# Cross-attention, causal self-attention and a mixture-of-experts feed-forward layer

A Trainium2 kernel in raw Bass, and a series of changes to it. Each change is traced through the code, then its result is given.

The kernel runs as a sequence of stages, each with its own block of per-engine instruction streams, and the stages hand results on through tensors such as `k.yT`, `k.ao` and `k.h2T_hi`. Many matmul operands are split into a high and a low part, and many products are summed from three passes (two in the self-attention value step). `cross_attention` and `self_attention` loop over the four batches, and `experts` loops over four pairs of experts. The tensor engine writes PSUM banks, the scalar and vector engines read them back, and the Pool engine splits weights and normalises probabilities. Semaphores order all of this. Several of them get an initial increment so that the first trip's wait for a free buffer is already met.

## The inputs

The reference program's inputs, by name, type and shape:

~~~text
x: float32 [4, 256, 128]
ctx_2048: float32 [4, 512, 256]
L0_xattn_Wq: float32 [128, 1024]
L0_xattn_Wkv: float32 [256, 2048]
L0_xattn_null_kv: float32 [2, 64]
L0_xattn_Wout: float32 [1024, 128]
L0_xattn_ln_scale: float32 [128]
L0_xattn_ln_bias: float32 [128]
L0_ffn_ln1_w: float32 [128]
L0_ffn_ln2_w: float32 [128]
L0_ffn_wq: float32 [128, 128]
L0_ffn_wk: float32 [128, 64]
L0_ffn_wv: float32 [128, 64]
L0_ffn_wo: float32 [128, 128]
L0_ffn_router_w: float32 [128, 8]
L0_ffn_w_gate: float32 [8, 128, 448]
L0_ffn_w_up: float32 [8, 128, 448]
L0_ffn_w_down: float32 [8, 448, 128]
~~~

## The kernel

This version passes the check below. Parts that the changes do not touch are left out, as marked.

~~~python
from contextlib import ExitStack
import concourse.bass as bass
from concourse import mybir
F32 = mybir.dt.float32
F32R = mybir.dt.float32r
BF16 = mybir.dt.bfloat16
U32 = mybir.dt.uint32
ALU = mybir.AluOpType
ACT = mybir.ActivationFunctionType
AX_X = mybir.AxisListType.X
P = 128
BANK = 512
B, N, D = 4, 256, 128
TOK = B * N
TT = TOK // P
QT = N // P
M, C = 512, 256
KT = M // P
CT = C // P
H, DH = 16, 64
INNER = H * DH
X_SCALE = DH ** -0.5
PROJ = 5
FH, KV, HD = 16, 8, 8
REP = FH // KV
F_SCALE = float(HD) ** -0.5
E, HID = 8, 448
HJ = 4
HP = HID // HJ
CH = TOK // BANK
MASKED = -1e30
def f(ap):
    return ap.bitcast(F32)
def in_tiles(dram):
    return dram.rearrange("b (t p) d -> p (b t) d", p=P)
# ... lines 36 to 55 left out
def load_and_split(nc, k, dram):
    with ExitStack() as ctx:
        def sb(name, shape, dt=F32):
            return ctx.enter_context(nc.sbuf_tensor(name, shape, dt))
        def sem(name):
            return ctx.enter_context(nc.semaphore(name))
# ... lines 62 to 74 left out
        pT = [ctx.enter_context(nc.psum_tensor(f"p_xnT{i}", [P, BANK], F32)) for i in range(2)]
        pS0 = ctx.enter_context(nc.psum_tensor("p_s0", [P, TT, H], F32))
        pU = ctx.enter_context(nc.psum_tensor("p_u", [H, D], F32))
# ... lines 78 to 86 left out
        def _(sp):
            sp.dma_start(k.x[:, :, :], in_tiles(dram["x"])).then_inc(x_in, 16)
            sp.dma_start(k.ident[:, :], dram["identity"]).then_inc(const_in, 16)
            for c in range(CT):
                sp.dma_start(wkv_raw[:, c, :], dram["L0_xattn_Wkv"][c * P:(c + 1) * P, :]).then_inc(wkv_in, 16)
            for half in range(2):
                sp.dma_start(wout_raw[half * DH:(half + 1) * DH, :, :],
                             dram["L0_xattn_Wout"].rearrange("(h r) d -> r h d", h=H)).then_inc(wout_in, 16)
        @block.scalar
        def _(act):
            act.dma_start(nk_row[:, :], dram["L0_xattn_null_kv"][0, :].partition_broadcast(P)).then_inc(null_in, 16)
            act.dma_start(nv_col[:, :], dram["L0_xattn_null_kv"][1, :].rearrange("(d o) -> d o", o=1)).then_inc(null_in, 16)
            for half in range(2):
                act.dma_start(wq_raw[:, :, half, :],
                              dram["L0_xattn_Wq"].rearrange("c (h d) -> c h d", h=H)).then_inc(wq_in, 16)
            act.wait_ge(norm["var"], 1)
            act.wait_ge(eps_set, 1)
            act.activation(std[:, :], mean_var[:, :, 1], ACT.Sqrt, bias=k.eps[:, 0:1]).then_inc(norm["std"], 1)
            act.wait_ge(wq_in, 32)
            act.activation(k.wq_hi[:, :, :, :], wq_raw[:, :, :, :], ACT.Copy).then_inc(wq_hi_s, 1)
            act.wait_ge(xnT_ps, 2)
            for i in range(2):
                last = act.activation(xnT[:, i * BANK:(i + 1) * BANK], pT[i][:, :], ACT.Copy)
            last.then_inc(xnT_ready, 1)
            act.wait_ge(xnT_ready, 1)
            act.activation(k.xnT_hi[:, :], xnT[:, :], ACT.Copy).then_inc(xnT_hi, 1)
            act.wait_ge(wkv_in, 32)
            act.activation(k.wkv_hi[:, :, :], wkv_raw[:, :, :], ACT.Copy).then_inc(wkv_hi_s, 1)
            act.wait_ge(wout_in, 32)
            act.activation(k.wout_hi[:, :, :], wout_raw[:, :, :], ACT.Copy).then_inc(wout_hi_s, 1)
            act.wait_ge(u_ps, 1)
            act.activation(k.u_hi[:, :], pU[:, :], ACT.Copy).then_inc(u_hi_s, 1)
        @block.gpsimd
        def _(pool):
            for i, eps in enumerate((1e-5, 1e-6, 1.0)):
                last = pool.memset(k.eps[:, i:i + 1], eps)
            last.then_inc(eps_set, 1)
            pool.memset(nv_diag[:, :, :], 0.0).then_inc(diag_zero, 1)
            pool.wait_ge(wq_hi_s, 1)
            pool.tensor_tensor(k.wq_lo[:, :, :, :], wq_raw[:, :, :, :], f(k.wq_hi[:, :, :, :]), ALU.subtract)
            pool.wait_ge(wout_hi_s, 1)
            pool.tensor_tensor(k.wout_lo[:, :, :], wout_raw[:, :, :], f(k.wout_hi[:, :, :]), ALU.subtract)
        @block.vector
        def _(dve):
            dve.wait_ge(x_in, 16)
            layer_stats(dve, norm, k.x, stats, mean_var)
            normalise(dve, norm, k.x, mean_var, std, rstd, xn).then_inc(xn_ready, 1)
            dve.wait_ge(null_in, 32)
            dve.wait_ge(diag_zero, 1)
            diagonal = nv_diag[:, :, :].rearrange("p a b -> p (a b)")[:, 0:H * H:H + 1]
            dve.tensor_copy(diagonal, nv_col[:, :].broadcast_to([DH, H])).then_inc(diag_set, 1)
            dve.wait_ge(wq_in, 32)
            dve.tensor_tensor(nk_wq[:, :, :], wq_raw[:, :, 0, :], nk_row[:, :].unsqueeze(1).broadcast_to([P, H, DH]),
                              ALU.mult).then_inc(w0_mul, 1)
            dve.wait_ge(w0_mul, 1)
            dve.tensor_reduce(w0[:, :], nk_wq[:, :, :], AX_X, ALU.add).then_inc(w0_ready, 1)
            dve.wait_ge(xnT_hi, 1)
            dve.tensor_tensor(k.xnT_lo[:, :], xnT[:, :], f(k.xnT_hi[:, :]), ALU.subtract)
            dve.wait_ge(s0_ps, 1)
            dve.tensor_scalar(k.s0n[:, :, :], pS0[:, :, :], -X_SCALE, None, ALU.mult)
            dve.wait_ge(wkv_hi_s, 1)
            dve.tensor_tensor(k.wkv_lo[:, :, :], wkv_raw[:, :, :], f(k.wkv_hi[:, :, :]), ALU.subtract)
            dve.wait_ge(u_hi_s, 1)
            dve.tensor_tensor(k.u_lo[:, :], pU[:, :], f(k.u_hi[:, :]), ALU.subtract)
        @block.tensor
        def _(pe):
            pe.wait_ge(xn_ready, 1)
            pe.wait_ge(const_in, 16)
            for t in range(TT):
                last = pe.transpose(pT[t // 4][:, (t % 4) * P:(t % 4 + 1) * P], xn[:, t, :], k.ident[:, :])
                if t % 4 == 3:
                    last.then_inc(xnT_ps, 1)
            pe.wait_ge(w0_ready, 1)
            pe.wait_ge(xnT_ready, 1)
            for t in range(TT):
                last = pe.matmul(pS0[:, t, :], xnT[:, t * P:(t + 1) * P], w0[:, :], start=True, stop=True)
            last.then_inc(s0_ps, 1)
            pe.wait_ge(diag_set, 1)
            pe.wait_ge(wout_in, 32)
            for h in range(H):
                last = pe.matmul(pU[:, :], nv_diag[:, h, :], wout_raw[0:DH, h, :], start=h == 0, stop=h == H - 1)
            last.then_inc(u_ps, 1)
def cross_attention(nc, k, dram):
    with ExitStack() as ctx:
        def sb(name, shape, dt=F32):
            return ctx.enter_context(nc.sbuf_tensor(name, shape, dt))
        def sem(name):
            return ctx.enter_context(nc.semaphore(name))
        def bank(name):
            return ctx.enter_context(nc.psum_tensor(name, [P, BANK], F32))
# ... lines 177 to 199 left out
        o_ps, o_hi_s, o_lo_s, wout_ps = sem("o_ps"), sem("o_hi_s"), sem("o_lo_s"), sem("wout_ps")
        p0_ps, p0_hi_s, p0_lo_s, y_ps, y_out = (sem(n) for n in ("p0_ps", "p0_hi_s", "p0_lo_s", "y_ps", "y_out"))
        UNITS = CT + H // 2 + 2 * KT
        block = ctx.enter_context(nc.Block())
        @block.sync
        def _(sp):
            context = dram["ctx_2048"].rearrange("b (t p) c -> p b t c", p=P)
            sp.dma_start(ctx_raw[:, :, :], context[:, 0, :, :]).then_inc(ctx_in, 16)
            with sp.Fori(1, B) as b:
                sp.wait_ge(proj_ps, b * UNITS - (UNITS - CT))
                sp.dma_start(ctx_raw[:, :, :], context[:, b, :, :]).then_inc(ctx_in, 16)
        @block.tensor
        def _(pe):
            with pe.Fori(0, B) as b:
                pe.wait_ge(y_out, b + 1)
                pe.wait_ge(ctx_in, (b + 1) * 16)
                for c in range(CT):
                    for t in range(KT):
                        last = pe.transpose(banks[c][:, t * P:(t + 1) * P], ctx_raw[:, t, c * P:(c + 1) * P],
                                            k.ident[:, :])
                    last.then_inc(proj_ps, 1)
                last = None
                pe.wait_ge(proj_lo, b * UNITS + CT)
                for u in range(CT, UNITS):
# ... lines 224 to 227 left out
                    for c in range(CT):
                        for x, w in ((cT_hi, k.wkv_hi), (cT_lo, k.wkv_hi), (cT_hi, k.wkv_lo)):
                            if u < CT + H // 2:
                                pair = u - CT
                                last = pe.matmul(out, w[:, c, pair * P:(pair + 1) * P], x[:, c, :],
                                                 start=i == 0, stop=i == 3 * CT - 1)
                            else:
                                t, half = divmod(u - CT - H // 2, 2)
                                last = pe.matmul(out, x[:, c, t * P:(t + 1) * P],
# ... lines 237 to 297 left out
                for t in range(QT):
                    last = pe.transpose(q_bank[0:H, t * P:(t + 1) * P], p0[:, t, :], k.ident[:, :])
                last.then_inc(p0_ps, 1)
                pe.wait_ge(p0_lo_s, b + 1)
                for i, (w, x) in enumerate(((k.u_hi, p0T_hi), (k.u_hi, p0T_lo), (k.u_lo, p0T_hi))):
                    last = pe.matmul(y_bank[:, 0:N], w[:, :], x[:, :], start=False, stop=i == 2)
                last.then_inc(y_ps, 1)
        @block.scalar
        def _(act):
            act.sem_inc(y_out, 1)
            with act.Fori(0, B) as b:
                for c in range(CT):
                    act.wait_ge(proj_ps, b * UNITS + c + 1)
                    act.activation(cT_hi[:, c, :], banks[c][:, :], ACT.Copy).then_inc(proj_hi, 1)
                for u in range(CT, UNITS):
                    src = banks[u % PROJ]
                    act.wait_ge(proj_ps, b * UNITS + u + 1)
                    if u < CT + H // 2:
                        h = 2 * (u - CT)
                        act.activation(keys[0:DH, h, :], src[0:DH, :], ACT.Copy)
                        last = act.activation(keys[DH:P, h + 1, :], src[DH:P, :], ACT.Copy)
                    else:
                        t, half = divmod(u - CT - H // 2, 2)
                        last = act.activation(vals[:, t, half * (H // 2):(half + 1) * (H // 2), 0:DH],
# ... lines 322 to 361 left out
                act.wait_ge(y_ps, b + 1)
                act.activation(k.yT[:, bass.ts(b, N)], y_bank[:, 0:N], ACT.Copy).then_inc(y_out, 1)
        @block.vector
        def _(dve):
            with dve.Fori(0, B) as b:
# ... lines 367 to 389 left out
                def maxima(h):
# ... lines 391 to 396 left out
                    dve.scalar_tensor_tensor(bias[:, h, :], neg_max[:, h, :], X_SCALE, s0b[:, :, h],
                                             ALU.mult, ALU.min).then_inc(bias_s, 1)
                    dve.wait_ge(bias_s, b * H + h + 1)
                    dve.tensor_tensor(d0[:, h, :], bias[:, h, :], s0b[:, :, h], ALU.subtract).then_inc(d0_s, 1)
# ... lines 401 to 433 left out
        def _(pool):
            with pool.Fori(0, B) as b:
                for h in range(H):
                    pool.wait_ge(p_exp, b * H * QT + QT * (h + 1))
                    pool.wait_ge(e0_s, b * H + h + 1)
                    pool.tensor_tensor(total[:, h, :], row_sum[:, h, :], e0[:, h, :], ALU.add).then_inc(total_s, 1)
                    if h >= 2:
                        pool.wait_ge(t_ps, b * 2 * H + 2 * (h - 1))
                    pool.wait_ge(rinv_s, b * H + h + 1)
                    pool.tensor_tensor(p0[:, :, h], e0[:, h, :], rinv[:, h, :], ALU.mult).then_inc(p0_s, 1)
                    for t in range(QT):
                        pool.tensor_scalar(p_norm[:, h % 2, t, :], p_raw[:, t, :], rinv[:, h, t:t + 1], 1.0,
                                           ALU.mult, ALU.mult).then_inc(p_norm_s, 1)
def stage_helpers(nc, ctx):
    def sb(name, shape, dt=F32):
        return ctx.enter_context(nc.sbuf_tensor(name, shape, dt))
    def sem(name):
        return ctx.enter_context(nc.semaphore(name))
    def bank(name, shape=(P, BANK)):
        return ctx.enter_context(nc.psum_tensor(name, list(shape), F32))
# ... lines 454 to 458 left out
def residual_and_projections(nc, k, dram):
    with ExitStack() as ctx:
# ... lines 461 to 481 left out
        def _(sp):
            sp.dma_start(scale_row[:, :], dram["L0_xattn_ln_scale"].partition_broadcast(P)).then_inc(rows_in, 16)
            sp.dma_start(bias_row[:, :], dram["L0_xattn_ln_bias"].partition_broadcast(P)).then_inc(rows_in, 16)
            sp.dma_start(ln1_row[:, :], dram["L0_ffn_ln1_w"].partition_broadcast(P)).then_inc(rows_in, 16)
            at = 0
            for name, heads in (("L0_ffn_wq", FH), ("L0_ffn_wk", KV), ("L0_ffn_wv", KV)):
                sp.dma_start(wqkv[:, at:at + heads, :], dram[name].rearrange("c (h d) -> c h d", d=HD)).then_inc(w_in, 16)
                at += heads
            for table, name in ((cos, "rope_cos"), (sin, "rope_sin")):
                sp.dma_start(table[:, :, :], dram[name].rearrange("(t p) d -> p t d", p=P)).then_inc(rope_in, 16)
        @block.gpsimd
        def _(pool):
            pool.wait_ge(rows_in, 48)
            pool.tensor_tensor(x_bias[:, :, :], k.x[:, :, :], over_tiles(bias_row), ALU.add).then_inc(x_bias_s, 1)
        @block.scalar
        def _(act):
            act.wait_ge(y_var, 1)
            act.activation(std[:, :], mean_var[:, :, 1], ACT.Sqrt, bias=k.eps[:, 1:2]).then_inc(y_std, 1)
            act.wait_ge(x1_var, 1)
            act.activation(std[:, :], mean_var[:, :, 1], ACT.Sqrt, bias=k.eps[:, 0:1]).then_inc(x1_std, 1)
            act.wait_ge(sq_s, 1)
            act.activation(rms[:, :], sum_sq[:, :], ACT.Sqrt, bias=k.eps[:, 1:2], scale=1.0 / D).then_inc(rms_s, 1)
            for i in range(2):
                act.wait_ge(hT_ps, i + 1)
                act.activation(hT[:, i * BANK:(i + 1) * BANK], pH[i][:, :], ACT.Copy).then_inc(hT_s, 1)
            for i in range(4):
                act.wait_ge(qkv_ps, i + 1)
                act.activation(qkv[:, 2 * i:2 * i + 2, :, :], pQ[i][:, :, :, :], ACT.Copy).then_inc(qkv_s, 1)
        @block.tensor
        def _(pe):
            for t in range(TT):
                last = pe.transpose(pY[t // 4][:, t % 4, :], k.yT[:, t * P:(t + 1) * P], k.ident[:, :])
            last.then_inc(y_ps, 1)
            pe.wait_ge(h_s, 1)
            for t in range(TT):
                last = pe.transpose(pH[t // 4][:, (t % 4) * P:(t % 4 + 1) * P], h[:, t, :], k.ident[:, :])
                if t % 4 == 3:
                    last.then_inc(hT_ps, 1)
            pe.wait_ge(w_in, 48)
            for t in range(TT):
                if t % 4 == 0:
                    pe.wait_ge(hT_s, t // 4 + 1)
                last = pe.matmul(pQ[t // 2][:, t % 2, :, :], hT[:, t * P:(t + 1) * P], wqkv[:, :, :], start=True, stop=True)
                if t % 2:
                    last.then_inc(qkv_ps, 1)
        @block.vector
        def _(dve):
            count = [0]
            def link(ins):
                count[0] += 1
                ins.then_inc(step, 1)
                dve.wait_ge(step, count[0])
            def stats_of(tile):
                for t in range(TT):
                    last = dve.bn_stats(stats[:, t, :], tile(t))
# ... lines 537 to 539 left out
                return last
            def normalised(dst, tile):
                link(dve.reciprocal(rstd[:, :], std[:, :]))
                for t in range(TT):
# ... lines 544 to 561 left out
            link(dve.tensor_tensor(sq[:, :, :], k.z[:, :, :], over_width(rrms), ALU.mult))
            dve.tensor_tensor(h[:, :, :], sq[:, :, :], over_tiles(ln1_row), ALU.mult).then_inc(h_s, 1)
            dve.wait_ge(qkv_s, 4)
            dve.wait_ge(rope_in, 32)
            NQK = FH + KV
# ... lines 567 to 581 left out
def self_attention(nc, k, dram):
    with ExitStack() as ctx:
        sb, sem, bank = stage_helpers(nc, ctx)
        STACK = 4 * HD
        GROUPS = FH * STACK // P
# ... lines 587 to 598 left out
        banks = [bank(f"bank4_{i}") for i in range(8)]
        s_bank, t_bank, o_bank, g_bank = banks[0:4], banks[4:6], banks[6], banks[7]
        mask_in, consts_s = sem("mask_in"), sem("consts_s")
        hi_s, lo_s, qkT_ps, qT_s, kT_s = (sem(n) for n in ("hi4_s", "lo4_s", "qkT_ps", "qT_s", "kT_s"))
        s_ps, max_s, p_exp, t_ps, t_hi_s, t_lo_s, o_ps, o_s, g_ps, rinv_s, sum_s, ao_s = (
            sem(f"{n}4") for n in ("s_ps", "max_s", "p_exp", "t_ps", "t_hi_s", "t_lo_s", "o_ps", "o_s", "g_ps",
                                   "rinv_s", "sum_s", "ao_s"))
        block = ctx.enter_context(nc.Block())
        def keys1(ap):
# ... lines 608 to 610 left out
        def key_heads(b):
            return k.rk[:, bass.ts(b, QT), :, :].rearrange("p t g d -> p (t g) d").unsqueeze(2)\
                .broadcast_to([P, QT * KV, REP, HD])
        @block.sync
        def _(sp):
            sp.dma_start(mask_f[:, :], dram["causal"]).then_inc(mask_in, 16)
        @block.tensor
        def _(pe):
            pe.wait_ge(consts_s, 2)
            pe.sem_inc(g_ps, 1)
            with pe.Fori(0, B) as b:
                pe.wait_ge(ao_s, b + 1)
                pe.wait_ge(lo_s, (b + 1) * 3)
                for src, dst in ((q_quad, 0), (k_quad, 2)):
                    for g in range(GROUPS):
                        for t in range(QT):
                            last = pe.transpose(banks[dst + g // 2][:, (g % 2) * N + t * P:(g % 2) * N + (t + 1) * P],
                                                f(src[:, t, 4 * g:4 * g + 4, :, :]).rearrange("p h a d -> p (h a d)"),
                                                k.ident[:, :])
                    last.then_inc(qkT_ps, 1)
                def scores(p):
# ... lines 632 to 645 left out
                def transpose_probs(p):
# ... lines 647 to 649 left out
                    for j in range(REP):
                        for t in range(QT):
                            pe.transpose(t_bank[0][:, j * N + t * P:j * N + (t + 1) * P], p_raw[:, p % 2, j, t, 0:P], k.ident[:, :])
                        last = pe.transpose(t_bank[1][:, j * P:(j + 1) * P], p_raw[:, p % 2, j, 1, P:2 * P], k.ident[:, :])
                    last.then_inc(t_ps, 1)
                def weighted_values(p):
                    pe.wait_ge(t_lo_s, b * KV + p + 1)
                    if p >= 1:
                        pe.wait_ge(o_s, b * KV + p)
                    for i, x in enumerate((pT_hi, pT_lo)):
                        pe.matmul(o_bank[0:2 * HD, :], v_pair[:, 0, p, :, :].rearrange("p a d -> p (a d)"),
                                  x[:, p % 2, 0:KEYS0], start=i == 0, stop=False)
                    for i, x in enumerate((pT_hi, pT_lo)):
                        last = pe.matmul(keys1(o_bank[0:2 * HD, :]), v_pair[:, 1, p, :, :].rearrange("p a d -> p (a d)"),
                                         x[:, p % 2, KEYS0:], start=False, stop=i == 1)
                    last.then_inc(o_ps, 1)
                for p in range(-1, KV + 1):
                    if p + 1 < KV:
                        scores(p + 1)
                    if 0 <= p - 1:
                        weighted_values(p - 1)
                    if 0 <= p < KV:
                        transpose_probs(p)
                pe.wait_ge(o_s, (b + 1) * KV)
                for p in range(KV):
                    for j in range(REP):
                        for t in range(QT):
                            at = (t * FH + REP * p + j) * 2 * HD
                            tile = oT[:, p, j, t * P:(t + 1) * P]
                            if p + j + t == 0:
                                pe.matmul(g_bank[:, at:at + 2 * HD], tile, k.ident[0:2 * HD, 0:2 * HD], start=True, stop=True)
                            else:
                                last = pe.transpose(g_bank[:, at:at + 2 * HD], tile, k.ident[0:2 * HD, 0:2 * HD])
                last.then_inc(g_ps, 1)
        @block.scalar
        def _(act):
            act.wait_ge(mask_in, 16)
            act.activation(mask[:, :], mask_f[:, :], ACT.Copy).then_inc(consts_s, 1)
            act.activation(ident_b[:, :], k.ident[:, :], ACT.Copy).then_inc(consts_s, 1)
            with act.Fori(0, B) as b:
                act.wait_ge(g_ps, b + 1)
                tiles = bass.ts(b, QT)
                for a in (0, 2):
                    act.activation(q_quad[:, :, :, a, :], k.rq[:, tiles, :, :], ACT.Copy, scale=F_SCALE)
                for a in (0, 1):
                    act.activation(key_slot(a), key_heads(b), ACT.Copy)
                act.activation(v_pair[:, :, :, 0, :], k.v[:, tiles, :, :], ACT.Copy).then_inc(hi_s, 1)
                act.wait_ge(qkT_ps, b * 2 + 1)
                for i in range(2):
                    last = act.activation(qT[:, 2 * i:2 * i + 2, :], banks[i][:, :].rearrange("p (g n) -> p g n", g=2), ACT.Copy)
                last.then_inc(qT_s, 1)
                def exponentials(p):
                    act.wait_ge(max_s, b * KV + p + 1)
                    if p >= 2:
                        act.wait_ge(t_ps, b * KV + p - 1)
                    for j in range(REP):
                        for t in range(QT):
                            n = (t + 1) * P
                            last = act.activation(p_raw[:, p % 2, j, t, 0:n], s_bank[(p % 2) * REP + j][:, t * N:t * N + n], ACT.Exp,
                                                  bias=neg_max[:, REP * p + j, t:t + 1],
                                                  accum_out=row_sum[:, t, REP * p + j:REP * p + j + 1])
                    last.then_inc(p_exp, 1)
                def probs_head(p):
                    act.wait_ge(t_ps, b * KV + p + 1)
                    if p >= 2:
                        act.wait_ge(o_ps, b * KV + p - 1)
                    act.activation(pT_hi[:, p % 2, 0:KEYS0], t_bank[0][:, :], ACT.Copy)
                    act.activation(pT_hi[:, p % 2, KEYS0:], t_bank[1][:, 0:KEYS1], ACT.Copy).then_inc(t_hi_s, 1)
                for p in range(-1, KV + 1):
                    if p + 1 < KV:
                        exponentials(p + 1)
                    if 0 <= p - 1:
                        act.wait_ge(o_ps, b * KV + p)
                        act.activation(oT[:, p - 1, :, :].rearrange("p j n -> p (j n)"), o_bank[0:2 * HD, :], ACT.Copy)\
                            .then_inc(o_s, 1)
                    if 0 <= p < KV:
                        probs_head(p)
        @block.vector
        def _(dve):
            dve.sem_inc(ao_s, 1)
            with dve.Fori(0, B) as b:
                tiles = bass.ts(b, QT)
                dve.wait_ge(hi_s, b + 1)
                for a in (1, 3):
                    last = dve.scalar_tensor_tensor(q_quad[:, :, :, a, :].rearrange("p t h d -> p (t h) d"),
                                                    k.rq[:, tiles, :, :].rearrange("p t h d -> p (t h) d"), F_SCALE,
                                                    f(q_quad[:, :, :, 0, :]).rearrange("p t h d -> p (t h) d"),
                                                    ALU.mult, ALU.subtract)
                last.then_inc(lo_s, 1)
                for a in (2, 3):
                    last = dve.tensor_tensor(key_slot(a), key_heads(b), f(key_slot(0)), ALU.subtract)
                last.then_inc(lo_s, 1)
                dve.tensor_tensor(v_pair[:, :, :, 1, :], k.v[:, tiles, :, :], f(v_pair[:, :, :, 0, :]), ALU.subtract).then_inc(lo_s, 1)
                dve.wait_ge(qkT_ps, b * 2 + 2)
                for i in range(2):
                    last = dve.tensor_copy(kT[:, 2 * i:2 * i + 2, :], banks[2 + i][:, :].rearrange("p (g n) -> p g n", g=2))
                last.then_inc(kT_s, 1)
                def maxima(p):
                    dve.wait_ge(s_ps, b * KV + p + 1)
                    for j in range(REP):
                        last = dve.tensor_reduce(neg_max[:, REP * p + j, :], s_bank[(p % 2) * REP + j][:, :].rearrange("p (t n) -> p t n", t=QT),
                                                 AX_X, ALU.max, negate=True)
                    last.then_inc(max_s, 1)
                def probs_tail(p):
                    dve.wait_ge(t_hi_s, b * KV + p + 1)
                    if p >= 2:
                        dve.wait_ge(o_ps, b * KV + p - 1)
                    dve.tensor_tensor(pT_lo[:, p % 2, 0:KEYS0], t_bank[0][:, :], f(pT_hi[:, p % 2, 0:KEYS0]), ALU.subtract)
                    dve.tensor_tensor(pT_lo[:, p % 2, KEYS0:], t_bank[1][:, 0:KEYS1], f(pT_hi[:, p % 2, KEYS0:]), ALU.subtract)\
                        .then_inc(t_lo_s, 1)
                for p in range(-1, KV + 1):
                    if p + 1 < KV:
                        maxima(p + 1)
                    if 0 <= p < KV:
                        probs_tail(p)
                dve.reciprocal(rinv[:, :, :], row_sum[:, :, :]).then_inc(rinv_s, 1)
                dve.wait_ge(g_ps, b + 2)
                dve.tensor_reduce(ao_sum[:, :, :, :].rearrange("p t h d -> p (t h) d"),
                                  g_bank[:, :].rearrange("p (g a d) -> p g d a", a=2, d=HD), AX_X, ALU.add).then_inc(sum_s, 1)
                dve.wait_ge(rinv_s, b + 1)
                dve.wait_ge(sum_s, b + 1)
                dve.tensor_tensor(k.ao[:, tiles, :, :].rearrange("p t h d -> p (t h) d"), ao_sum[:, :, :, :].rearrange("p t h d -> p (t h) d"),
                                  rinv[:, :, :].rearrange("p t h -> p (t h)").unsqueeze(2).broadcast_to([P, QT * FH, HD]),
                                  ALU.mult).then_inc(ao_s, 1)
def route(nc, k, dram):
    with ExitStack() as ctx:
# ... lines 776 to 793 left out
        def _(sp):
            sp.dma_start(wo[:, :], dram["L0_ffn_wo"]).then_inc(w_in, 16)
            sp.dma_start(router[:, :], dram["L0_ffn_router_w"]).then_inc(w_in, 16)
            sp.dma_start(ln2_row[:, :], dram["L0_ffn_ln2_w"].partition_broadcast(P)).then_inc(w_in, 16)
            sp.dma_start(iota[:, :], dram["expert_ids"].partition_broadcast(P)).then_inc(w_in, 16)
        @block.tensor
        def _(pe):
            for t in range(TT):
                last = pe.transpose(pT[t // 4][:, (t % 4) * P:(t % 4 + 1) * P],
                                    k.ao[:, t, :, :].rearrange("p h d -> p (h d)"), k.ident[:, :])
            last.then_inc(aoT_ps, 1)
            pe.wait_ge(w_in, 64)
            pe.wait_ge(aoT_s, 1)
            for t in range(TT):
                last = pe.matmul(pA[t // 4][:, t % 4, :], aoT[:, t * P:(t + 1) * P], wo[:, :], start=True, stop=True)
            last.then_inc(att_ps, 1)
            pe.wait_ge(h2_s, 1)
            for t in range(TT):
                last = pe.transpose(pH[t // 4][:, (t % 4) * P:(t % 4 + 1) * P], h2[:, t, :], k.ident[:, :])
            last.then_inc(h2T_ps, 1)
            pe.wait_ge(h2T_s, 1)
            for t in range(TT):
                last = pe.matmul(pL[:, t, :], h2T[:, t * P:(t + 1) * P], router[:, :], start=True, stop=True)
            last.then_inc(logit_ps, 1)
        @block.scalar
        def _(act):
            act.wait_ge(aoT_ps, 1)
            for i in range(2):
                last = act.activation(aoT[:, i * BANK:(i + 1) * BANK], pT[i][:, :], ACT.Copy)
            last.then_inc(aoT_s, 1)
            act.wait_ge(sq_s, 1)
            act.activation(rms[:, :], sum_sq[:, :], ACT.Sqrt, bias=k.eps[:, 1:2], scale=1.0 / D).then_inc(rms_s, 1)
            act.wait_ge(h2T_ps, 1)
            for i in range(2):
                last = act.activation(h2T[:, i * BANK:(i + 1) * BANK], pH[i][:, :], ACT.Copy)
            last.then_inc(h2T_s, 1)
            for i in range(2):
                last = act.activation(k.h2T_hi[:, i * BANK:(i + 1) * BANK], pH[i][:, :], ACT.Copy)
            last.then_inc(h2T_hi_s, 1)
            act.wait_ge(shifted_s, 1)
            act.activation(expd[:, :, :], logits[:, :, :], ACT.Exp).then_inc(exp_s, 1)
        @block.gpsimd
        def _(pool):
            pool.wait_ge(x2_s, 1)
            pool.tensor_tensor(k.x12[:, :, :], k.x1[:, :, :], k.x2[:, :, :], ALU.add)
        @block.vector
        def _(dve):
# ... lines 841 to 856 left out
            dve.wait_ge(w_in, 64)
            dve.tensor_tensor(h2[:, :, :], sq[:, :, :], over_tiles(ln2_row), ALU.mult).then_inc(h2_s, 1)
            dve.wait_ge(h2T_hi_s, 1)
            for i in range(2):
# ... lines 861 to 885 left out
def experts(nc, k, dram):
    with ExitStack() as ctx:
# ... lines 888 to 904 left out
        PAIRS = E // 2
        U = CH * HJ
        block = ctx.enter_context(nc.Block())
        def fetch(sp, e, i):
            sp.dma_start(gu_raw[:, i, 0, :], dram["L0_ffn_w_gate"][e, :, :]).then_inc(raw_in[i], 16)
            sp.dma_start(gu_raw[:, i, 1, :], dram["L0_ffn_w_up"][e, :, :]).then_inc(raw_in[i], 16)
            sp.dma_start(dn_raw[:, i, :, :], dram["L0_ffn_w_down"][e, :, :].rearrange("(j r) d -> r j d", j=HJ))\
                .then_inc(raw_in[i], 16)
        @block.sync
        def _(sp):
            for i in range(2):
                fetch(sp, i, i)
            with sp.Fori(1, PAIRS) as g:
                for i in range(2):
                    sp.wait_ge(split_s, g * 2 + i - 1)
                    fetch(sp, g * 2 + i, i)
        @block.gpsimd
        def _(pool):
            def split(i, nth, free):
                pool.wait_ge(raw_in[i], nth)
                if free is not None:
                    pool.wait_ge(down_ps, free)
                pool.tensor_tensor(dn_hi[:, i, :, :], dn_raw[:, i, :, :],
                                   k.eps[0:HP, 2:3].unsqueeze(2).broadcast_to([HP, HJ, D]), ALU.mult)
                pool.tensor_scalar(gu_hi[:, i, :, :], gu_raw[:, i, :, :], 1.0, 1.0, ALU.mult, ALU.mult).then_inc(hi_made, 1)
            def tails(i, made):
                pool.wait_ge(hi_made, made)
                pool.tensor_tensor(gu_lo[:, i, :, :], gu_raw[:, i, :, :], f(gu_hi[:, i, :, :]), ALU.subtract)
                pool.tensor_tensor(dn_lo[:, i, :, :], dn_raw[:, i, :, :], f(dn_hi[:, i, :, :]), ALU.subtract).then_inc(split_s, 1)
            for i in range(2):
                split(i, 48, None)
                tails(i, i + 1)
            with pool.Fori(1, PAIRS) as g:
                for i in range(2):
                    split(i, (g + 1) * 48, (g * 2 + i - 1) * U)
                    tails(i, g * 2 + i + 1)
        @block.tensor
        def _(pe):
            pe.sem_inc(w_ps, CH)
            with pe.Fori(0, PAIRS) as g:
                def weight_rows(i):
                    pe.wait_ge(wcol_s, g + 1)
                    pe.wait_ge(w_s, (g * 2 + i + 1) * CH)
                    for c in range(CH):
                        for t in range(4):
                            last = pe.transpose(w_bank[c][:, t * P:(t + 1) * P],
                                                wcol[:, i, 4 * c + t:4 * c + t + 1].broadcast_to([P, P]), k.ident[:, :])
                        last.then_inc(w_ps, 1)
                def gate_up(n):
                    i, (c, j) = n // U, divmod(n % U, HJ)
                    if n >= 2:
                        pe.wait_ge(mul_s, g * 2 * U + n - 1)
                    for which, out in ((0, g_bank[n % 2]), (1, u_bank[n % 2])):
                        for m, (w, x) in enumerate(((gu_hi, k.h2T_hi), (gu_hi, k.h2T_lo), (gu_lo, k.h2T_hi))):
                            last = pe.matmul(out[0:HP, :], w[:, i, which, j * HP:(j + 1) * HP],
                                             x[:, c * BANK:(c + 1) * BANK], start=m == 0, stop=m == 2)
                    last.then_inc(gu_ps, 1)
                def down(n):
                    i, (c, j) = n // U, divmod(n % U, HJ)
                    pe.wait_ge(a_lo_s, g * 2 * U + n + 1)
                    if j == 0 and i == 1:
                        pe.wait_ge(part_s, g * 2 * CH + c + 1)
                    for m, (w, x) in enumerate(((dn_hi, act_hi), (dn_hi, act_lo), (dn_lo, act_hi))):
                        last = pe.matmul(d_bank[c][:, :], w[:, i, j, :], x[:, n % 2, :],
                                         start=j == 0 and m == 0, stop=j == HJ - 1 and m == 2)
                    last.then_inc(down_ps, 1)
                pe.wait_ge(acc_s, (g + 1) * 2 * CH)
                for n in range(2 * U + 2):
                    if n < 2 * U:
                        if n % U == 0:
                            pe.wait_ge(split_s, g * 2 + n // U + 1)
                            weight_rows(n // U)
                        gate_up(n)
                    if n >= 2:
                        down(n - 2)
        @block.scalar
        def _(act):
            act.sem_inc(w_s, CH)
            with act.Fori(0, PAIRS) as g:
                def silu(n):
                    act.wait_ge(gu_ps, g * 2 * U + n + 1)
                    if n >= 2:
                        act.wait_ge(mul_s, g * 2 * U + n - 1)
                    act.activation(gate[:, n % 2, :], g_bank[n % 2][0:HP, :], ACT.Silu).then_inc(silu_s, 1)
                def head(n):
                    act.wait_ge(mul_s, g * 2 * U + n + 1)
                    if n >= 2:
                        act.wait_ge(down_ps, g * 2 * U + n - 1)
                    act.activation(act_hi[:, n % 2, :], act_f[:, n % 2, :], ACT.Copy).then_inc(a_hi_s, 1)
                for n in range(2 * U + 1):
                    if n < 2 * U:
                        if n % U == 0:
                            for c in range(CH):
                                act.wait_ge(w_ps, (g * 2 + n // U + 1) * CH + c + 1)
                                act.activation(wide[:, n // U, c * BANK:(c + 1) * BANK], w_bank[c][:, :], ACT.Copy).then_inc(w_s, 1)
                        silu(n)
                    if n >= 1:
                        head(n - 1)
        @block.vector
        def _(dve):
            dve.sem_inc(acc_s, 2 * CH)
            with dve.Fori(0, PAIRS) as g:
                dve.wait_ge(w_ps, (g * 2 + 1) * CH)
                dve.tensor_copy(wcol[:, :, :], k.weights[:, :, bass.ts(g, 2)].rearrange("p t e -> p e t")).then_inc(wcol_s, 1)
                def product(n):
                    if n >= 2:
                        dve.wait_ge(a_lo_s, g * 2 * U + n - 1)
                    dve.wait_ge(silu_s, g * 2 * U + n + 1)
                    dve.tensor_tensor(act_f[:, n % 2, :], u_bank[n % 2][0:HP, :], gate[:, n % 2, :], ALU.mult).then_inc(mul_s, 1)
                def tail(n):
                    dve.wait_ge(a_hi_s, g * 2 * U + n + 1)
                    dve.tensor_tensor(act_lo[:, n % 2, :], act_f[:, n % 2, :], f(act_hi[:, n % 2, :]), ALU.subtract).then_inc(a_lo_s, 1)
                def accumulate(i, c):
                    at = g * 2 * CH + i * CH + c + 1
                    cols = slice(c * BANK, (c + 1) * BANK)
                    dve.wait_ge(down_ps, g * 2 * U + i * U + (c + 1) * HJ)
                    dve.wait_ge(w_s, at + CH)
                    dve.tensor_tensor(part[:, c, :], d_bank[c][:, :], wide[:, i, cols], ALU.mult).then_inc(part_s, 1)
                    dve.wait_ge(part_s, at)
                    dve.tensor_tensor(k.moeT[:, cols], k.moeT[:, cols], part[:, c, :], ALU.add).then_inc(acc_s, 1)
                for n in range(2 * U + 3):
                    if n < 2 * U:
                        product(n)
                    if 1 <= n <= 2 * U:
                        tail(n - 1)
                    if n >= HJ + 2 and (n - 2) % HJ == 0:
                        accumulate(*divmod((n - 2) // HJ - 1, CH))
def write_out(nc, k, out):
    with ExitStack() as ctx:
# ... lines 1034 to 1039 left out
        def _(pe):
            for t in range(TT):
                last = pe.transpose(pM[t // 4][:, t % 4, :], k.moeT[:, t * P:(t + 1) * P], k.ident[:, :])
                if t % 4 == 3:
                    last.then_inc(moe_ps, 1)
        @block.vector
        def _(dve):
            for i in range(2):
                dve.wait_ge(moe_ps, i + 1)
                dve.tensor_tensor(res[:, 4 * i:4 * i + 4, :], k.x12[:, 4 * i:4 * i + 4, :], pM[i][:, :, :], ALU.add).then_inc(res_s, 1)
        @block.sync
        def _(sp):
            for i in range(2):
                sp.wait_ge(res_s, i + 1)
                sp.dma_start(in_tiles(out)[:, 4 * i:4 * i + 4, :], res[:, 4 * i:4 * i + 4, :]).then_inc(out_s, 16)
            sp.wait_ge(out_s, 32)
def build(nc, dram, out):
    k = Kernel()
    with ExitStack() as ctx:
        def sb(name, shape, dt=F32):
            return ctx.enter_context(nc.sbuf_tensor(name, shape, dt))
        k.x, k.ident, k.eps = sb("x", [P, TT, D]), sb("ident", [P, P]), sb("eps", [P, 3])
        k.yT = sb("yT", [P, TOK])
        with ExitStack() as own:
            def sw(name, shape, dt=F32R):
                return own.enter_context(nc.sbuf_tensor(name, shape, dt))
            k.wq_hi, k.wq_lo = (sw(f"wq_{s}", [P, H, 2, DH]) for s in ("hi", "lo"))
            k.wkv_hi, k.wkv_lo = (sw(f"wkv_{s}", [P, CT, 2 * INNER]) for s in ("hi", "lo"))
            k.wout_hi, k.wout_lo = (sw(f"wout_{s}", [P, H, D]) for s in ("hi", "lo"))
            k.xnT_hi, k.xnT_lo = (sw(f"xnT_{s}", [P, TOK]) for s in ("hi", "lo"))
            k.u_hi, k.u_lo = (sw(f"u_{s}", [H, D]) for s in ("hi", "lo"))
# ... lines 1071 to 1073 left out
        k.x1, k.x2, k.x12, k.z = (sb(n, [P, TT, D]) for n in ("x1", "x2", "x12", "z"))
        k.rq, k.rk, k.v = sb("rq", [P, TT, FH, HD]), sb("rk", [P, TT, KV, HD]), sb("v", [P, TT, KV, HD])
        k.ao = sb("ao", [P, TT, FH, HD])
        k.h2T_hi, k.h2T_lo = sb("h2T_hi", [P, TOK], F32R), sb("h2T_lo", [P, TOK], F32R)
        k.weights, k.moeT = sb("weights", [P, TT, E]), sb("moeT", [P, TOK])
# ... lines 1079 to 1096 left out
def kernel(**inputs):
# ... lines 1098 to 1102 left out
    dram = {name: nc.dram_tensor(f"in_{name}", a.shape, mybir.dt.from_np(a.dtype), kind="ExternalInput").ap()
            for name, a in arrays.items()}
    out = nc.dram_tensor("out", (B, N, D), F32, kind="ExternalOutput").ap()
# ... lines 1106 to 1109 left out
~~~

## The check

Each version is built for the chip and then run in the instruction-level simulator with its race detector on. The run must end, and the outputs must be finite and agree with the reference within bounds. A version can fail by a data race (a PSUM bank conflict among them), a semaphore race, a deadlock, NaN or inf, wrong values, a read of memory that it has not written, or a refusal by the build. The simulator fills memory that was never written with NaN and refuses most reads of bytes that still belong to an earlier tile.

## Change 1, to the kernel above

~~~diff
--- before.py
+++ after.py
@@ -995,7 +995,7 @@
                     if n < 2 * U:
                         if n % U == 0:
                             for c in range(CH):
-                                act.wait_ge(w_ps, (g * 2 + n // U + 1) * CH + c + 1)
+                                act.wait_ge(w_ps, (g * 2 + n // U) * CH + c + 1)
                                 act.activation(wide[:, n // U, c * BANK:(c + 1) * BANK], w_bank[c][:, :], ACT.Copy).then_inc(w_s, 1)
                         silu(n)
                     if n >= 1:
~~~

The scalar engine's wait on `w_ps` before it copies `w_bank[c]` into `wide` in `experts` is lowered by `CH`, and `pe.sem_inc(w_ps, CH)` stays as it was. Two things are to be checked: whether the lowered count is reached only after the current expert's transposes into `w_bank[c]` have finished, and whether the `w_s` increment after that copy still tells the vector engine that `wide` holds that expert's weights.

`pe.sem_inc(w_ps, CH)` stands before the tensor engine's loop and puts 2 on `w_ps` with no transpose behind it. `weight_rows` adds 1 per bank, after four transposes. At g = 0 and n = 0 the scalar engine now asks for c + 1, which is 1 for c = 0 and 2 for c = 1. The initial 2 covers both.

In `experts` the scalar engine has only `act.sem_inc(w_s, CH)` ahead of this copy's wait. The tensor engine must first pass `pe.wait_ge(split_s, g * 2 + n // U + 1)`, which needs three weight DMAs and the Pool split, and then `wcol_s`. So the copy reads `w_bank[0]` before this stage has written it. Earlier stages have written that bank, so those bytes still belong to an earlier tile, and the read is refused.

`accumulate(0, 0)` waits for `w_s` at 3, the initial 2 plus this copy. The count still reports a finished copy, but `wide` does not hold the expert's weights. A chip would multiply by stale values.

Verdict: it reads memory that it has not written, or goes out of bounds.

Result: the version read memory that it had not written, or went out of bounds.

~~~text
RuntimeError: Attempt to read data for psum tensor w_bank0 (id: 42) accessed memory that's potentially conflicting with
  - p_qkv2 (line 453, 
~~~

## Change 2, to the kernel above

~~~diff
--- before.py
+++ after.py
@@ -304,7 +304,6 @@
                 last.then_inc(y_ps, 1)
         @block.scalar
         def _(act):
-            act.sem_inc(y_out, 1)
             with act.Fori(0, B) as b:
                 for c in range(CT):
                     act.wait_ge(proj_ps, b * UNITS + c + 1)
@@ -617,9 +616,8 @@
         @block.tensor
         def _(pe):
             pe.wait_ge(consts_s, 2)
-            pe.sem_inc(g_ps, 1)
             with pe.Fori(0, B) as b:
-                pe.wait_ge(ao_s, b + 1)
+                pe.wait_ge(ao_s, b)
                 pe.wait_ge(lo_s, (b + 1) * 3)
                 for src, dst in ((q_quad, 0), (k_quad, 2)):
                     for g in range(GROUPS):
~~~

The initial increments of `y_out` in `cross_attention` and `g_ps` in `self_attention` are removed, and the tensor engine's wait on `ao_s` is lowered by one. Two things are to be checked: whether the tensor engine's wait for `y_out` at `b + 1` can be met in every iteration, and whether the waits on `g_ps` at `b + 1` and `b + 2` can be met by the increments that remain.

At b = 0 the tensor engine's first wait in `cross_attention` is `pe.wait_ge(y_out, b + 1)`, which asks for 1. The increment that remains sits on the scalar engine's copy of `y_bank` into `k.yT`, the last line of its iteration. That iteration begins with `act.wait_ge(proj_ps, b * UNITS + c + 1)`, also asking for 1. `proj_ps` is raised by `last.then_inc(proj_ps, 1)` after the tensor engine's transposes, which stand below its `y_out` wait. With both counts at 0, the tensor engine waits for the scalar engine and the scalar engine for the tensor engine.

In `self_attention` the scalar engine asks for `g_ps` at 1 before it raises `hi_s`. The vector engine needs `hi_s` to raise `lo_s`, and the tensor engine needs `lo_s` at 3 before the transposes that raise `g_ps`. That is a second circle, and the vector engine's wait at `b + 2` would lack one increment as well. `cross_attention` is the earlier stage, because its `k.yT` feeds the projections, so the kernel stops there first.

Verdict: it deadlocks.

Result: the version deadlocked.

~~~text
DeadlockException: Deadlock detected!
simulate(): machine quiescent with 7 timeline(s) still parked — deadlock:
  Core 0: ACT waits for PE, PE waits for ACT.
  The program has branches, so an instruction said to be still to come may never run.
  Core 0: ACT is stuck at I-1137 (Activation, kernel.py:310): proj_ps (Sem126) is 0 and must be >= 1. PE I-229 (Matmult, kernel.py:218) would add 1, but comes 4 instructions after I-224, where PE is stuck; 17 more instructions would add to it.
  Core 0: PE is stuck at I-224 (RegisterAlu, just before kernel.py:218): y_out (Sem154) is 0 and must be >= 1. ACT I-1683 (Activation, kernel.py:362) would add 1, but comes 278 instructions after I-1137, where ACT is stuck.
[cut]
~~~

## Change 3, to the kernel above

~~~diff
--- before.py
+++ after.py
@@ -763,7 +763,7 @@
                     if 0 <= p < KV:
                         probs_tail(p)
                 dve.reciprocal(rinv[:, :, :], row_sum[:, :, :]).then_inc(rinv_s, 1)
-                dve.wait_ge(g_ps, b + 2)
+                dve.wait_ge(g_ps, b + 1)
                 dve.tensor_reduce(ao_sum[:, :, :, :].rearrange("p t h d -> p (t h) d"),
                                   g_bank[:, :].rearrange("p (g a d) -> p g d a", a=2, d=HD), AX_X, ALU.add).then_inc(sum_s, 1)
                 dve.wait_ge(rinv_s, b + 1)
@@ -940,7 +940,6 @@
                     tails(i, g * 2 + i + 1)
         @block.tensor
         def _(pe):
-            pe.sem_inc(w_ps, CH)
             with pe.Fori(0, PAIRS) as g:
                 def weight_rows(i):
                     pe.wait_ge(wcol_s, g + 1)
~~~

The vector engine's wait on `g_ps` before it reduces `g_bank` is lowered by one, and the initial `pe.sem_inc(w_ps, CH)` in `experts` is removed. Two things are to be checked: whether `g_ps` at `b + 1` is reached only after the current iteration's transposes into `g_bank`, and whether the waits on `w_ps` before `wcol` and `wide` are written can be met by the increments from `weight_rows`.

`pe.sem_inc(g_ps, 1)` stays, so `g_ps` is 1 before any transpose into `g_bank`. At b = 0 the lowered wait asks for exactly 1. `g_bank` is `banks[7]`. The q and k transposes use banks 0 to 3, the probability transposes 4 and 5, and the weighted values 6, so bank 7 is first written by the one matmul and 31 transposes at the end of the iteration.

After `probs_tail(7)` the vector engine has only the reciprocal left before the reduction. The tensor engine still has `weighted_values(7)`, which waits for that same `probs_tail(7)`, then the wait for `o_s` at 8, then those 32 writes. The reduction therefore reads `g_bank` while its bytes still belong to an earlier tile. A chip would sum stale data.

In `experts` the vector engine waits for `w_ps` at 2 before writing `wcol`, and `weight_rows` waits for `wcol_s` at 1 before raising `w_ps`. Without the initial 2 these block each other. `experts` reads `k.h2T_hi`, which `route` makes after `k.ao` is complete, so the `g_bank` read is met first.

Verdict: it reads memory that it has not written, or goes out of bounds.

Result: the version read memory that it had not written, or went out of bounds.

~~~text
RuntimeError: Attempt to read data for psum tensor bank4_7 (id: 28) accessed memory that's potentially conflicting with
  - p_qkv3 (line 453, 
~~~

## Change 4, to the kernel above

~~~diff
--- before.py
+++ after.py
@@ -726,7 +726,6 @@
                         probs_head(p)
         @block.vector
         def _(dve):
-            dve.sem_inc(ao_s, 1)
             with dve.Fori(0, B) as b:
                 tiles = bass.ts(b, QT)
                 dve.wait_ge(hi_s, b + 1)
@@ -1002,9 +1001,8 @@
                         head(n - 1)
         @block.vector
         def _(dve):
-            dve.sem_inc(acc_s, 2 * CH)
             with dve.Fori(0, PAIRS) as g:
-                dve.wait_ge(w_ps, (g * 2 + 1) * CH)
+                dve.wait_ge(w_ps, g * 2 * CH)
                 dve.tensor_copy(wcol[:, :, :], k.weights[:, :, bass.ts(g, 2)].rearrange("p t e -> p e t")).then_inc(wcol_s, 1)
                 def product(n):
                     if n >= 2:
@@ -1018,7 +1016,7 @@
                     at = g * 2 * CH + i * CH + c + 1
                     cols = slice(c * BANK, (c + 1) * BANK)
                     dve.wait_ge(down_ps, g * 2 * U + i * U + (c + 1) * HJ)
-                    dve.wait_ge(w_s, at + CH)
+                    dve.wait_ge(w_s, at)
                     dve.tensor_tensor(part[:, c, :], d_bank[c][:, :], wide[:, i, cols], ALU.mult).then_inc(part_s, 1)
                     dve.wait_ge(part_s, at)
                     dve.tensor_tensor(k.moeT[:, cols], k.moeT[:, cols], part[:, c, :], ALU.add).then_inc(acc_s, 1)
~~~

The initial increments of `ao_s` and `acc_s` are removed, and the vector engine's waits on `w_ps` and `w_s` in `experts` are lowered by `CH`. Two things are to be checked: whether the tensor engine's waits on `ao_s` and `acc_s` can be met in their first iterations, and whether the lowered `w_s` wait in `accumulate` is met only after the matching columns of `wide` are written.

At b = 0 `pe.wait_ge(ao_s, b + 1)` asks for 1. The increment that remains is on the vector engine's write of `k.ao`, the last line of its iteration. The scalar engine passes its `g_ps` wait on `pe.sem_inc(g_ps, 1)` and raises `hi_s`. The vector engine then raises `lo_s` to 3 and stops at `dve.wait_ge(qkT_ps, b * 2 + 2)`, asking for 2. `qkT_ps` reaches 2 only after the q and k transposes, which the tensor engine issues below its `ao_s` wait. The tensor engine waits for the vector engine, and the vector engine waits for the tensor engine.

`acc_s` closes a second circle in `experts`. The tensor engine asks for 4 at g = 0, `accumulate` raises it, and `accumulate` needs `down_ps` at 4 from matmuls below that wait.

`act.sem_inc(w_s, CH)` stays, so `w_s` starts at 2. `accumulate(0, 0)` asks for 1 and `accumulate(0, 1)` for 2, and both counts are met before any copy into `wide`. The circle on `acc_s` lies in a later stage, so the circle on `ao_s` stops the kernel first.

Verdict: it deadlocks.

Result: the version deadlocked.

~~~text
DeadlockException: Deadlock detected!
simulate(): machine quiescent with 9 timeline(s) still parked — deadlock:
  Core 0: DVE waits for PE, PE waits for DVE.
  The program has branches, so an instruction said to be still to come may never run.
  Core 0: DVE is stuck at I-3178 (TensorCopy, kernel.py:744): qkT_ps (Sem176) is 0 and must be >= 2. PE I-2763 (Matmult, kernel.py:627) would add 1, but comes 8 instructions after I-2754, where PE is stuck; 1 more instruction would add to it.
  Core 0: PE is stuck at I-2754 (RegisterAlu, just before kernel.py:627): ao_s4 (Sem190) is 0 and must be >= 1. DVE I-3259 (TensorTensor, kernel.py:770) would add 1, but comes 53 instructions after I-3178, where DVE is stuck.
[cut]
~~~

## Change 5, to the kernel above

~~~diff
--- before.py
+++ after.py
@@ -211,7 +211,7 @@
         @block.tensor
         def _(pe):
             with pe.Fori(0, B) as b:
-                pe.wait_ge(y_out, b + 1)
+                pe.wait_ge(y_out, b)
                 pe.wait_ge(ctx_in, (b + 1) * 16)
                 for c in range(CT):
                     for t in range(KT):
@@ -304,7 +304,6 @@
                 last.then_inc(y_ps, 1)
         @block.scalar
         def _(act):
-            act.sem_inc(y_out, 1)
             with act.Fori(0, B) as b:
                 for c in range(CT):
                     act.wait_ge(proj_ps, b * UNITS + c + 1)
@@ -617,9 +616,8 @@
         @block.tensor
         def _(pe):
             pe.wait_ge(consts_s, 2)
-            pe.sem_inc(g_ps, 1)
             with pe.Fori(0, B) as b:
-                pe.wait_ge(ao_s, b + 1)
+                pe.wait_ge(ao_s, b)
                 pe.wait_ge(lo_s, (b + 1) * 3)
                 for src, dst in ((q_quad, 0), (k_quad, 2)):
                     for g in range(GROUPS):
@@ -687,7 +685,7 @@
             act.activation(mask[:, :], mask_f[:, :], ACT.Copy).then_inc(consts_s, 1)
             act.activation(ident_b[:, :], k.ident[:, :], ACT.Copy).then_inc(consts_s, 1)
             with act.Fori(0, B) as b:
-                act.wait_ge(g_ps, b + 1)
+                act.wait_ge(g_ps, b)
                 tiles = bass.ts(b, QT)
                 for a in (0, 2):
                     act.activation(q_quad[:, :, :, a, :], k.rq[:, tiles, :, :], ACT.Copy, scale=F_SCALE)
@@ -726,7 +724,6 @@
                         probs_head(p)
         @block.vector
         def _(dve):
-            dve.sem_inc(ao_s, 1)
             with dve.Fori(0, B) as b:
                 tiles = bass.ts(b, QT)
                 dve.wait_ge(hi_s, b + 1)
@@ -763,7 +760,7 @@
                     if 0 <= p < KV:
                         probs_tail(p)
                 dve.reciprocal(rinv[:, :, :], row_sum[:, :, :]).then_inc(rinv_s, 1)
-                dve.wait_ge(g_ps, b + 2)
+                dve.wait_ge(g_ps, b + 1)
                 dve.tensor_reduce(ao_sum[:, :, :, :].rearrange("p t h d -> p (t h) d"),
                                   g_bank[:, :].rearrange("p (g a d) -> p g d a", a=2, d=HD), AX_X, ALU.add).then_inc(sum_s, 1)
                 dve.wait_ge(rinv_s, b + 1)
@@ -940,11 +937,10 @@
                     tails(i, g * 2 + i + 1)
         @block.tensor
         def _(pe):
-            pe.sem_inc(w_ps, CH)
             with pe.Fori(0, PAIRS) as g:
                 def weight_rows(i):
                     pe.wait_ge(wcol_s, g + 1)
-                    pe.wait_ge(w_s, (g * 2 + i + 1) * CH)
+                    pe.wait_ge(w_s, (g * 2 + i) * CH)
                     for c in range(CH):
                         for t in range(4):
                             last = pe.transpose(w_bank[c][:, t * P:(t + 1) * P],
@@ -968,7 +964,7 @@
                         last = pe.matmul(d_bank[c][:, :], w[:, i, j, :], x[:, n % 2, :],
                                          start=j == 0 and m == 0, stop=j == HJ - 1 and m == 2)
                     last.then_inc(down_ps, 1)
-                pe.wait_ge(acc_s, (g + 1) * 2 * CH)
+                pe.wait_ge(acc_s, g * 2 * CH)
                 for n in range(2 * U + 2):
                     if n < 2 * U:
                         if n % U == 0:
@@ -979,7 +975,6 @@
                         down(n - 2)
         @block.scalar
         def _(act):
-            act.sem_inc(w_s, CH)
             with act.Fori(0, PAIRS) as g:
                 def silu(n):
                     act.wait_ge(gu_ps, g * 2 * U + n + 1)
@@ -995,16 +990,15 @@
                     if n < 2 * U:
                         if n % U == 0:
                             for c in range(CH):
-                                act.wait_ge(w_ps, (g * 2 + n // U + 1) * CH + c + 1)
+                                act.wait_ge(w_ps, (g * 2 + n // U) * CH + c + 1)
                                 act.activation(wide[:, n // U, c * BANK:(c + 1) * BANK], w_bank[c][:, :], ACT.Copy).then_inc(w_s, 1)
                         silu(n)
                     if n >= 1:
                         head(n - 1)
         @block.vector
         def _(dve):
-            dve.sem_inc(acc_s, 2 * CH)
             with dve.Fori(0, PAIRS) as g:
-                dve.wait_ge(w_ps, (g * 2 + 1) * CH)
+                dve.wait_ge(w_ps, g * 2 * CH)
                 dve.tensor_copy(wcol[:, :, :], k.weights[:, :, bass.ts(g, 2)].rearrange("p t e -> p e t")).then_inc(wcol_s, 1)
                 def product(n):
                     if n >= 2:
@@ -1018,7 +1012,7 @@
                     at = g * 2 * CH + i * CH + c + 1
                     cols = slice(c * BANK, (c + 1) * BANK)
                     dve.wait_ge(down_ps, g * 2 * U + i * U + (c + 1) * HJ)
-                    dve.wait_ge(w_s, at + CH)
+                    dve.wait_ge(w_s, at)
                     dve.tensor_tensor(part[:, c, :], d_bank[c][:, :], wide[:, i, cols], ALU.mult).then_inc(part_s, 1)
                     dve.wait_ge(part_s, at)
                     dve.tensor_tensor(k.moeT[:, cols], k.moeT[:, cols], part[:, c, :], ALU.add).then_inc(acc_s, 1)
~~~

The initial increments of `y_out`, `g_ps`, `ao_s`, `w_ps`, `w_s` and `acc_s` are removed, and waits on these semaphores are lowered. Two things are to be checked: whether every wait on `y_out`, `g_ps` and `ao_s` drops by exactly the removed increment, and whether the waits on `w_ps`, `w_s` and `acc_s` still order each write and read of `w_bank`, `wcol`, `wide` and `d_bank`.

`y_out`, `g_ps` and `ao_s` each lose 1. Their waits go from `b + 1` to `b`, and the vector engine's `g_ps` wait from `b + 2` to `b + 1`. Each wait thus asks for the same completed work: b earlier iterations, or for the `g_bank` reduction b + 1 including this one. At b = 0 a wait for 0 passes, so no circle forms.

`w_ps` and `w_s` lose 2 and `acc_s` loses 4, and so do their waits. For expert e = 2g + i, `weight_rows` waits for `w_s` at 2e, all earlier copies out of `w_bank`. The copy of bank c waits for `w_ps` at 2e + c + 1, which includes its own four transposes, since matmuls complete in program order (the Trainium skill, "TensorE: Matmul & The Clock Gate").

`wcol` is rewritten at `w_ps` 4g, after both transposed sets of every earlier pair. `accumulate` waits for `w_s` at 2e + c + 1, its own columns of `wide`. `acc_s` at 4g covers every earlier pair's reads of `wide` and `d_bank`, the copies into `wide` follow that wait through `w_ps`, and the unchanged `part_s` wait guards `d_bank` within a pair.

Verdict: it passes the check.

Result: the version passed the check.

## Change 6, on top of change 5

~~~diff
--- before.py
+++ after.py
@@ -118,7 +118,7 @@
             act.activation(k.u_hi[:, :], pU[:, :], ACT.Copy).then_inc(u_hi_s, 1)
         @block.gpsimd
         def _(pool):
-            for i, eps in enumerate((1e-5, 1e-6, 1.0)):
+            for i, eps in enumerate((1e-5, 1e-6)):
                 last = pool.memset(k.eps[:, i:i + 1], eps)
             last.then_inc(eps_set, 1)
             pool.memset(nv_diag[:, :, :], 0.0).then_inc(diag_zero, 1)
@@ -669,15 +669,13 @@
                     if 0 <= p < KV:
                         transpose_probs(p)
                 pe.wait_ge(o_s, (b + 1) * KV)
+                pe.wait_ge(consts_s, 2)
                 for p in range(KV):
                     for j in range(REP):
                         for t in range(QT):
                             at = (t * FH + REP * p + j) * 2 * HD
-                            tile = oT[:, p, j, t * P:(t + 1) * P]
-                            if p + j + t == 0:
-                                pe.matmul(g_bank[:, at:at + 2 * HD], tile, k.ident[0:2 * HD, 0:2 * HD], start=True, stop=True)
-                            else:
-                                last = pe.transpose(g_bank[:, at:at + 2 * HD], tile, k.ident[0:2 * HD, 0:2 * HD])
+                            last = pe.transpose(g_bank[:, at:at + 2 * HD], oT[:, p, j, t * P:(t + 1) * P],
+                                                k.ident[0:2 * HD, 0:2 * HD])
                 last.then_inc(g_ps, 1)
         @block.scalar
         def _(act):
@@ -921,9 +919,9 @@
                 pool.wait_ge(raw_in[i], nth)
                 if free is not None:
                     pool.wait_ge(down_ps, free)
-                pool.tensor_tensor(dn_hi[:, i, :, :], dn_raw[:, i, :, :],
-                                   k.eps[0:HP, 2:3].unsqueeze(2).broadcast_to([HP, HJ, D]), ALU.mult)
-                pool.tensor_scalar(gu_hi[:, i, :, :], gu_raw[:, i, :, :], 1.0, 1.0, ALU.mult, ALU.mult).then_inc(hi_made, 1)
+                pool.wait_ge(raw_in[0], 48)
+                pool.tensor_scalar(gu_hi[:, i, :, :], gu_raw[:, i, :, :], 1.0, 1.0, ALU.mult, ALU.mult)
+                pool.tensor_scalar(dn_hi[:, i, :, :], dn_raw[:, i, :, :], 1.0, 1.0, ALU.mult, ALU.mult).then_inc(hi_made, 1)
             def tails(i, made):
                 pool.wait_ge(hi_made, made)
                 pool.tensor_tensor(gu_lo[:, i, :, :], gu_raw[:, i, :, :], f(gu_hi[:, i, :, :]), ALU.subtract)
@@ -1052,7 +1050,7 @@
     with ExitStack() as ctx:
         def sb(name, shape, dt=F32):
             return ctx.enter_context(nc.sbuf_tensor(name, shape, dt))
-        k.x, k.ident, k.eps = sb("x", [P, TT, D]), sb("ident", [P, P]), sb("eps", [P, 3])
+        k.x, k.ident, k.eps = sb("x", [P, TT, D]), sb("ident", [P, P]), sb("eps", [P, 2])
         k.yT = sb("yT", [P, TOK])
         with ExitStack() as own:
             def sw(name, shape, dt=F32R):
~~~

The first write of `g_bank` becomes a transpose, `dn_hi` is made by `tensor_scalar` after `gu_hi`, the third column of `k.eps` goes, and waits on `consts_s` and `raw_in[0]` are added. Two things are to be checked: whether every transpose into `g_bank` overwrites old contents without the leading matmul, and whether `hi_made`, now incremented by the `dn_hi` write, covers both tiles that `tails` reads.

The 32 transposes start at `at`, a distinct multiple of 16, so together they cover all 512 columns once. `w_bank[c]` in `experts` is already rewritten for eight experts by transposes alone, so `pe.transpose` overwrites. The Trainium skill ("PSUM — Partial Sum Buffer") describes transposes packed into one bank, each flagged as first: this clears status bits, not data, and nothing accumulates. The leading matmul is therefore not needed. The added `consts_s` wait for 2 was already passed before the loop.

`gu_hi` is written first and `dn_hi` second, with `hi_made` on the second. By the Trainium skill ("GPSIMD Engine Reference") a core starts an instruction after finishing its share of the one before, and completion needs all eight cores. `dn_hi` has 112 partitions, so the core for 112 to 127 only answers, and `gu_lo` reads that core's own `gu_hi` rows. `hi_made` covers both tiles.

The printed reads of `k.eps` use columns 0 and 1. `split(0, 48, None)` runs first and waits for `raw_in[0]` at 48, so the added wait is always met.

Verdict: it passes the check.

Result: the version passed the check.

## Change 7, to the kernel above

~~~diff
--- before.py
+++ after.py
@@ -211,7 +211,7 @@
         @block.tensor
         def _(pe):
             with pe.Fori(0, B) as b:
-                pe.wait_ge(y_out, b + 1)
+                pe.wait_ge(y_out, b)
                 pe.wait_ge(ctx_in, (b + 1) * 16)
                 for c in range(CT):
                     for t in range(KT):
@@ -304,7 +304,6 @@
                 last.then_inc(y_ps, 1)
         @block.scalar
         def _(act):
-            act.sem_inc(y_out, 1)
             with act.Fori(0, B) as b:
                 for c in range(CT):
                     act.wait_ge(proj_ps, b * UNITS + c + 1)
~~~

The scalar engine's initial increment of `y_out` in `cross_attention` is removed, and the tensor engine's wait on `y_out` at the top of its loop drops from `b + 1` to `b`. Two things are to be checked: whether `y_out` at `b` is reached only after the previous iteration's copy of `y_bank` into `k.yT`, and whether every other use of `y_out` is right without the initial increment.

`y_out` is raised by `act.activation(k.yT[:, bass.ts(b, N)], y_bank[:, 0:N], ACT.Copy).then_inc(y_out, 1)`, once per iteration, when the copy completes. With the count starting at 0, the value b means that the copies of iterations 0 to b - 1 are done. The tensor engine's wait stands above everything it writes in iteration b, so the matmuls into `y_bank[:, 0:N]` come after the previous copy has read the bank.

At b = 0 the wait asks for 0 and passes. The tensor engine goes on to `ctx_in` at 16, which the first context DMA supplies, and its transposes raise `proj_ps` for the scalar engine. At b = 3 it asks for 3, which three earlier copies supply.

The printed uses of `y_out` are its creation, this wait and this increment. The copy itself waits for `y_ps` at `b + 1`, raised by the last matmul of the same iteration. The copy that the wait at b needs therefore depends on no tensor work later than iteration b - 1, and no circle closes.

Verdict: it passes the check.

Result: the version passed the check.
